# A change to a kernel

A Trainium2 kernel in raw Bass. Each change is traced through the code before it is run; then its result is given, and at the end why.

## The inputs

From the reference program:

~~~python
kernel_name = 'mk_gnn_resnorm_d1_gnn_r8_8cd8c2'
_drawn_inputs = setup_inputs
def setup_inputs(seed: int=0):
    np.random.seed(seed)
    _w = jnp.asarray
    def _rec_inputs():
        import jax
        import jax.numpy as jnp
        _gk = jax.random.key(seed)
        x = -0.000202 + 1 * jax.random.normal(jax.random.fold_in(_gk, 1), (6250, 128), jnp.float32)
        _s = jax.random.randint(jax.random.fold_in(_gk, 2), (100000,), 0, 6250, jnp.int32)
        _d = jax.random.randint(jax.random.fold_in(_gk, 3), (100000,), 0, 6250, jnp.int32)
        _loop = jnp.arange(6250, dtype=jnp.int32)
        src = jnp.concatenate([_s, _d, _loop])
        dst = jnp.concatenate([_d, _s, _loop])
        _o = jnp.argsort(dst, stable=True)
        src = src[_o]
        dst = dst[_o]
        edge_attr_128 = -6.47781e-05 + 0.999943 * jax.random.normal(jax.random.fold_in(_gk, 11), (206250, 128), jnp.float32)
        return (x, src, dst, edge_attr_128)
    x, src, dst, edge_attr_128 = _rec_inputs()
    def _L0_gnn_setup():
        import jax, jax.numpy as jnp
        import numpy as np
        N_NODES = 6250
        N_EDGES = 200000
        F = 128
        UNITS = 128
        def leaky_relu2(x):
            return jnp.where(x > 0, x, 0.2 * x)
        def glorot(key, shape):
            lim = np.sqrt(6.0 / (shape[0] + shape[1]))
            return jax.random.uniform(key, shape, jnp.float32, -lim, lim)
        key = jax.random.key(seed)
        ks = jax.random.split(key, 8)
        node = jax.random.normal(ks[0], (N_NODES, F), jnp.float32)
        edge = jax.random.normal(ks[1], (N_EDGES, F), jnp.float32)
        edge_index = jax.random.randint(ks[2], (N_EDGES, 2), 0, N_NODES, jnp.int64)
        W_lin = glorot(ks[3], (F, UNITS))
        b_lin = jnp.zeros((UNITS,), jnp.float32)
        W_att = glorot(ks[4], (2 * F, UNITS))
        b_att = jnp.zeros((UNITS,), jnp.float32)
        w_alpha = glorot(ks[5], (UNITS, 1))
        return {'node': node, 'edge': edge, 'edge_index': edge_index, 'W_lin': W_lin, 'b_lin': b_lin, 'W_att': W_att, 'b_att': b_att, 'w_alpha': w_alpha}
    _L0_gnn_all = _L0_gnn_setup()
    _L0_gnn_in = {k: v for k, v in _L0_gnn_all.items() if k in ('W_lin', 'b_lin', 'W_att', 'b_att', 'w_alpha')}
    del _L0_gnn_all
    return {'x': x, 'src': src, 'dst': dst, 'edge_attr_128': edge_attr_128, 'L0_gnn_W_lin': _L0_gnn_in['W_lin'], 'L0_gnn_b_lin': _L0_gnn_in['b_lin'], 'L0_gnn_W_att': _L0_gnn_in['W_att'], 'L0_gnn_b_att': _L0_gnn_in['b_att'], 'L0_gnn_w_alpha': _L0_gnn_in['w_alpha']}
def setup_inputs(seed=0):
    import zlib
    import numpy as np
    out = dict(_drawn_inputs(seed))
    spreads = {'L0_gnn_b_lin': (0.0, 0.1), 'L0_gnn_b_att': (0.0, 0.8)}
    factors = {}
    for name, (base, spread) in spreads.items():
        noise = np.random.default_rng([zlib.crc32(name.encode()), seed]).standard_normal(out[name].shape)
        drawn = base * np.exp(spread * noise) if base else spread * noise
        out[name] = jnp.asarray(drawn.astype(out[name].dtype))
    for name, factor in factors.items():
        out[name] = (out[name] * factor).astype(out[name].dtype)
    return out
~~~

## The kernel

This version passes the check below. Parts that the changes do not touch are left out, as marked.

~~~python
from contextlib import ExitStack
import concourse.bass as bass
from concourse import mybir
F32 = mybir.dt.float32
BF16 = mybir.dt.bfloat16
I32 = mybir.dt.int32
U16 = mybir.dt.uint16
ALU = mybir.AluOpType
ACT = mybir.ActivationFunctionType
AX_X = mybir.AxisListType.X
P = 128
BIG = float(2.0 ** 100)
LOW = float(2.0 ** 90)
EPS = 1e-5
SLOPE = 0.2
def gnn_kernel(nc, x, src, dst, w_lin, b_lin, w_att, b_att, w_alpha, out):
    N, F = x.shape
    E = src.shape[0]
    NB = -(-N // P)
    TAIL = N - (NB - 1) * P
    T = -(-E // P)
    FULL = E // T
    REST = E - FULL * T
    WIDTH = 2048
    PIECE = WIDTH // 2
    LOCAL = WIDTH.bit_length() - 1
    PHASES = LOCAL + P.bit_length() - 1
    SROWS = E // WIDTH
    SREST = E - SROWS * WIDTH
    C = 4
    CHUNK = C * P
    PER = 4
    UNIT = CHUNK // PER
    NUNITS = (E + NB * (UNIT - 1)) // UNIT
    NCH = -(-NUNITS // PER)
    SLOTS = 14
    AHEAD = 4
    U = 8
    HALF = U // 2
    R = 2 * F + 1
    BODIES = (NCH - AHEAD - 1) // U
    PAD_ROW = NB * P
    PAD_PLACES = NB * (UNIT - 1)
    PROWS = -(-PAD_PLACES // WIDTH)
    PC = PROWS * WIDTH // P
    EDGE_ROWS = SROWS + 1
    SENDER_BITS = 13
    MARK = 1 << 30
# ... lines 49 to 52 left out
    RUNS = 2 * (PHASES - LOCAL)
    def phase_of(run):
        return LOCAL + (run + 1) // 2
# ... lines 56 to 64 left out
    PAD_AT = ends_in[0]
    assert starts_in[0] == PAD_AT == 0
    table = nc.dram_tensor("qv_table", [NB * P + 1, 2 * F], F32, kind="Internal").ap()
    pads_dram = nc.dram_tensor("pads", [P, PC], F32, kind="Internal").ap()
    blocks_dram = nc.dram_tensor("unit_blocks", [1, SLOTS * P], I32, kind="Internal").ap()
    with ExitStack() as ctx:
        def sb(name, shape, dt):
            return ctx.enter_context(nc.sbuf_tensor(name, shape, dt))
        def psum(name, shape, dt):
            return ctx.enter_context(nc.psum_tensor(name, shape, dt))
        def sem(name):
            return ctx.enter_context(nc.semaphore(name))
        identf = sb("identf", [P, P], F32)
        identb = sb("identb", [P, P], BF16)
        other = sb("other", [P, P], BF16)
        part_f = sb("part_f", [P, 1], F32)
        onesf = sb("onesf", [P, P], F32)
        part_i = sb("part_i", [P, 1], I32)
        bit_i = sb("bit_i", [P, LOCAL], I32)
        sign_of = sb("sign_of", [P, PHASES - LOCAL], F32)
        past_edges = sb("past_edges", [P, 1], F32)
        tail_sign = sb("tail_sign", [P, 1], F32)
        x_sb = sb("x_sb", [P, NB, F], F32)
        w3 = sb("w3", [P, 3 * F], F32)
        bias3 = sb("bias3", [1, 3 * F], F32)
# ... lines 90 to 94 left out
        xT = sb("xT", [P, 2, P], F32)
        qv_out = sb("qv_out", [P, 2, 2 * F], F32)
        parts_mem = sb("parts_mem", [P, NB * 3 * F], BF16)
        sums = sb("sums", [P, NB, F + 1], F32)
        keys_i = sb("keys_i", [P, 2, WIDTH], I32)
        keys = keys_i[:].bitcast(F32)
        recv_mem = sb("recv_mem", [P, SLOTS * P], I32)
        recv, blocks_all = recv_mem[:, 0:T], recv_mem
        lanes = sb("lanes", [P, WIDTH], BF16)
        lane_rows = sb("lane_rows", [P, WIDTH], BF16)
        block_of, counting = lanes[:, 0:T], lane_rows[:, 0:T]
        signs = sb("signs", [P, NB + 1], F32)
        thresholds = sb("thresholds", [P, NB + 1], F32)
        block_i = sb("block_i", [P, NB + 1], I32)
        sign_sums = sb("sign_sums", [P, NB + 1], F32)
        twice = sb("twice", [P, NB], F32)
        edges_of = sb("edges_of", [P, NB], F32)
        nb_f = sb("nb_f", [P, NB], F32)
        nb_i = sb("nb_i", [P, NB], I32)
        ends = sb("ends", [P, NB], F32)
# ... lines 115 to 118 left out
        pad_up = sb("pad_up", [P, PC], F32)
        pad_turn = sb("pad_turn", [P, PC], F32)
        pad_sign = sb("pad_sign", [P, PC], F32)
        pad_block = sb("pad_block", [P, 2, PC], F32)
        unit_i = sb("unit_i", [P, SLOTS], I32)
        unit_no = sb("unit_no", [P, SLOTS], F32)
        passed = sb("passed", [P, SLOTS, NB], F32)
        blk_f = sb("blk_f", [P, SLOTS], F32)
        blk_i = sb("blk_i", [P, SLOTS], I32)
        senders = sb("senders", [P, WIDTH], I32)
        lane_bits = keys_i[:, 1 - ends_in[-1], :]
        blocks = sb("blocks", [1, SLOTS * P], I32)
        fresh = sb("fresh", [P, SLOTS * P], F32)
        peaks = sb("peaks", [P, 1 + SLOTS * P], F32)
        index = sb("index", [P, U, C], I32)
        rows = sb("rows", [P, U, C, R], F32)
        onehotT = sb("onehotT", [P, 4, CHUNK], BF16)
        leaky = sb("leaky", [P, 2, CHUNK], F32)
        unit_low = sb("unit_low", [P, PER], F32)
# ... lines 138 to 140 left out
        recip = sb("recip", [P, NB], F32)
        offset = sb("offset", [P, NB], F32)
        spare = keys.rearrange("p a w -> p (a w)")
        weightsT = spare[:, 0:2 * CHUNK].rearrange("p (s e) -> p s e", s=2)
        weights = spare[:, 2 * CHUNK:4 * CHUNK].rearrange("p (s e) -> p s e", s=2)
        sloped = spare[:, 4 * CHUNK:6 * CHUNK].rearrange("p (s e) -> p s e", s=2)
        stats = spare[:, 0:6 * NB].rearrange("p (b s) -> p b s", s=6)
        moments = spare[:, 6 * NB:8 * NB].rearrange("p (b s) -> p b s", s=2)
        turned_ps = psum("turned_ps", [P, WIDTH], F32)
        lane_rows_ps = turned_ps[:, 0:2 * CHUNK].bitcast(BF16)
        spread_ps = turned_ps[:, 0:CHUNK]
        weights_ps = turned_ps[:, CHUNK:2 * CHUNK]
        totals = turned_ps[:, 3 * CHUNK:4 * CHUNK]
        unit_sums_ps = turned_ps[:, 2 * CHUNK:4 * CHUNK].rearrange("p (i c) -> p i c", i=PER)[:, :, 0:F + 1]
        hidden_ps = psum("hidden_ps", [P, 2, CHUNK], F32)
        masked_ps = psum("masked_ps", [P, 2, CHUNK], F32)
        p_parts = parts_mem[:].rearrange("p (b s f) -> p b s f", s=3, f=F)
        elu_work = parts_mem[:].bitcast(F32)[:, 0:NB * F].rearrange("p (b f) -> p b f", f=F)
        p_f32 = sums[:, :, 0:F]
        senders_at = senders[:].rearrange("q (c p) -> q p c", p=P)
        lanes_at = lanes[:].rearrange("q (c p) -> q p c", p=P)
        filled = sem("filled")
        consts = sem("consts")
        consts_v = sem("consts_v")
# ... lines 165 to 176 left out
        run_done = sem("run_done")
# ... lines 178 to 190 left out
        pad_row_ready = sem("pad_row_ready")
        pad_stored = sem("pad_stored")
        w_cols_ready = sem("w_cols_ready")
        unpacked = sem("unpacked")
        lessened = sem("lessened")
        split = sem("split")
        indexed = sem("indexed")
        gathered = [sem(f"gathered{r}") for r in range(U)]
        lanes_ready = sem("lanes_ready")
        lane_rows_ps_done = sem("lane_rows_ps_done")
        lane_rows_ready = sem("lane_rows_ready")
        fresh_ready = sem("fresh_ready")
        spread_done = sem("spread_done")
        onehotT_ready = sem("onehotT_ready")
        hidden_done = sem("hidden_done")
        sloped_ready = sem("sloped_ready")
        leaky_ready = sem("leaky_ready")
        masked_done = sem("masked_done")
        ones_ready = sem("ones_ready")
        unit_low_ready = sem("unit_low_ready")
        new_low_ready = sem("new_low_ready")
        old_low_ready = sem("old_low_ready")
# ... lines 213 to 230 left out
        PAIRS_X = NB // 2
        assert NB % 2 == 1
        SLICES = PHASES - LOCAL
        BY = NB // SLICES
        LEAD = 2
        FILLS = 10
        assert SLICES * BY == NB
        SPLITS = [[(0, 0), (1, 0)], [(2, 0), (0, 1)], [(3, 0), (1, 1)], [(4, 0), (5, 0), (2, 1)],
                  [(6, 0), (3, 1), (4, 1)], [(5, 1), (6, 1)]]
        ALL_SPLITS = sum(len(step) for step in SPLITS)
        assert len(SPLITS) == PHASES - LOCAL - 1 and ALL_SPLITS == 2 * SLICES
        BATCHES = [(0, 3), (3, 6), (6, 7)]
        LAST_V = 3
        assert BATCHES[-1][1] * BY == NB
        def chunks(eng, step, of_half=None):
            def body(i, n):
                for j in range(n):
                    if of_half is None:
                        step(i, j)
                    else:
                        if j % HALF == 0:
                            of = of_half(i, j)
                        step(i, j, of[j % HALF * PER:(j % HALF + 1) * PER])
# ... lines 254 to 257 left out
        def blocks_of(engine, i, first, n):
            return nc.values_load_multi_w_load_instructions(
                blocks[:, bass.ds((i * U + first) * PER, n * PER)], engines=(engine,), min_val=0, max_val=NB - 1,
                skip_runtime_bounds_check_because="they are counts of blocks, clamped to NB - 1")[1]
        def place(i, j):
            return i * (U // C) + j // C, j % C * C
        def past(k, n):
            return not isinstance(k, int) or k >= n
        def real(k):
            return not isinstance(k, int) or k < NCH
        block = ctx.enter_context(nc.Block())
        @block.sync
        def _(sp):
            LAST = 96
            sp.dma_start(recv[0:LAST, :], src[0:LAST * T].rearrange("(p c) -> p c", c=T)).then_inc(edges_in, 16)
            for s, a in enumerate((src, dst)):
                sp.dma_start(keys_i[0:LAST, s, :],
                             a[0:LAST * WIDTH].rearrange("(p c) -> p c", c=WIDTH)).then_inc(edges_in, 16)
            sp.wait_ge(filled, 2)
            sp.dma_start(recv[LAST:FULL, :], src[LAST * T:FULL * T].rearrange("(p c) -> p c", c=T)).then_inc(edges_in, 16)
            sp.dma_start(recv[FULL:FULL + 1, 0:REST],
                         src[FULL * T:E].rearrange("(p c) -> p c", p=1)).then_inc(edges_in, 16)
            for s, a in enumerate((src, dst)):
                sp.dma_start(keys_i[LAST:SROWS, s, :],
                             a[LAST * WIDTH:SROWS * WIDTH].rearrange("(p c) -> p c", c=WIDTH)).then_inc(edges_in, 16)
                sp.dma_start(keys_i[SROWS:SROWS + 1, s, 0:SREST],
                             a[SROWS * WIDTH:E].rearrange("(p c) -> p c", p=1)).then_inc(edges_in, 16)
            sp.wait_ge(filled, 4)
            sp.dma_start(w3[:, 0:F], w_att[0:F, :]).then_inc(weights_in, 16)
            sp.dma_start(w3[:, F:2 * F], w_att[F:2 * F, :]).then_inc(weights_in, 16)
            sp.dma_start(w3[:, 2 * F:3 * F], w_lin).then_inc(weights_in, 16)
            sp.dma_start(bias3[0:1, 0:F], b_att.rearrange("(a d) -> a d", a=1)).then_inc(weights_in, 16)
            sp.dma_start(bias3[0:1, 2 * F:3 * F], b_lin.rearrange("(a d) -> a d", a=1)).then_inc(weights_in, 16)
            sp.dma_start(w_row[:], w_alpha.rearrange("d a -> a d")).then_inc(weights_in, 16)
            sp.dma_start(w_col[:], w_alpha).then_inc(weights_in, 16)
            sp.dma_start(x_sb[:, 0:NB - 1, :],
                         x[0:(NB - 1) * P, :].rearrange("(b p) f -> p b f", p=P)).then_inc(x_in, 16)
            sp.dma_start(x_sb[0:TAIL, NB - 1, :], x[(NB - 1) * P:N, :]).then_inc(x_in, 16)
            def store_rows(b, j):
                sp.wait_ge(qv_ready, b + 1)
                sp.dma_start(table[bass.ds(b * P, P), :], qv_out[:, j, :]).then_inc(qv_stored[j], 16)
            with sp.Fori(0, PAIRS_X) as i:
                for j in (0, 1):
                    store_rows(i * 2 + j, j)
            store_rows(NB - 1, 0)
            sp.wait_ge(pad_row_ready, 3)
            sp.dma_start(table[PAD_ROW:PAD_ROW + 1, :], pad_row[:]).then_inc(pad_stored, 16)
            sp.wait_ge(blk_ready, 1)
            sp.dma_start(blocks_dram.rearrange("a (p g) -> (a p) g", g=SLOTS), blk_i[:]).then_inc(blk_stored, 16)
            sp.wait_ge(blk_stored, 16)
            sp.dma_start(blocks[:], blocks_dram).then_inc(blk_loaded, 16)
            sp.dma_start(blocks_all[:], blocks_dram.to_broadcast([P, SLOTS * P])).then_inc(blk_loaded, 16)
            for first, end in BATCHES:
                last = min(end * BY, NB - LAST_V)
                sp.wait_ge(normed_a, last)
                sp.dma_start(out[first * BY * P:last * P, :].rearrange("(b p) f -> p b f", p=P),
                             x_sb[:, first * BY:last, :]).then_inc(stored, 16)
            sp.wait_ge(normed_v, LAST_V)
            sp.dma_start(out[(NB - LAST_V) * P:(NB - 1) * P, :].rearrange("(b p) f -> p b f", p=P),
                         x_sb[:, NB - LAST_V:NB - 1, :]).then_inc(stored, 16)
            sp.dma_start(out[(NB - 1) * P:N, :], x_sb[0:TAIL, NB - 1, :]).then_inc(stored, 16)
            sp.wait_ge(qv_stored[0], 16 * (PAIRS_X + 1))
            sp.wait_ge(qv_stored[1], 16 * PAIRS_X)
            sp.wait_ge(stored, 16 * (len(BATCHES) + 2))
        @block.gpsimd
        def _(pool):
            g = nc.gpsimd
            g.iota(block_i[:], pattern=[[1, NB + 1]], base=0, channel_multiplier=0).then_inc(consts, 1)
            g.iota(part_i[:], pattern=[[0, 1]], base=0, channel_multiplier=1).then_inc(consts, 1)
            g.iota(pad_i[:], pattern=[[1, PC]], base=0, channel_multiplier=PC).then_inc(consts, 1)
            g.iota(unit_i[:], pattern=[[1, SLOTS]], base=0, channel_multiplier=SLOTS).then_inc(consts, 1)
            pool.wait_ge(filled, 7)
            for t, one in ((identf, 1.0), (identb, 1.0), (other, 0.0)):
                g.affine_select(out=t[:], in_=t[:], compare_op=ALU.not_equal, fill=one, base=0,
                                pattern=[[-1, P]], channel_multiplier=1).then_inc(consts, 1)
            pool.wait_ge(pads_ready, 1)
            g.dma_start(pads_dram, pad_turn[:]).then_inc(pads_stored, 16)
            pool.wait_ge(pads_stored, 16)
            g.dma_start(keys[EDGE_ROWS:EDGE_ROWS + PROWS, PAD_AT, :],
                        pads_dram.rearrange("p c -> (p c)").rearrange("(q w) -> q w", w=WIDTH)).then_inc(pads_in, 16)
            pool.wait_ge(split, 1 + ALL_SPLITS)
            g.memset(sums[:], 0.0).then_inc(cleared, 1)
            pool.wait_ge(qv_stored[0], 16 * (PAIRS_X + 1))
            pool.wait_ge(qv_stored[1], 16 * PAIRS_X)
            pool.wait_ge(pad_stored, 16)
            def gather(i, j):
                k = i * U + j
                pool.wait_ge(indexed, k + 1)
                if past(k, U):
                    pool.wait_ge(chunk_sums_done, k - U + 1)
                pool.nop(nofuse=True)
                for c in range(C):
                    g.indirect_dma_start(
                        out=rows[:, j, c, 0:2 * F], out_offset=None, in_=table,
                        in_offset=bass.IndirectOffsetOnAxis(ap=index[:, j, c:c + 1], axis=0),
                    ).then_inc(gathered[j], 16)
            chunks(pool, gather)
        @block.scalar
        def _(act):
            a = nc.scalar
            act.wait_ge(prepared, 2)
            act.wait_ge(consts_v, 3)
            def count_pass(b):
                act.wait_ge(signed, b + 1)
                at = bass.ds(b + 1, 1)
                a.activation(counting, block_of, ACT.Sign, bias=thresholds[:, at],
                             accum_out=signs[:, at]).then_inc(signed, 1)
            act.wait_ge(x_in, 32)
            def stage_x(b, j):
                if past(b, 2):
                    act.wait_ge(xT_ps, b - 1)
                a.activation(x_turn[:, j, :], x_sb[:, bass.ds(b, 1), :].rearrange("p a f -> p (a f)"),
                             ACT.Copy).then_inc(x_staged, 1)
            def copy_xT(b, j):
                act.wait_ge(xT_ps, b + 1)
                a.activation(xT[:, j, :], masked_ps[:, j, 0:P], ACT.Copy).then_inc(xT_ready, 1)
            def copy_pqv(b, j, round):
                act.wait_ge(pqv_ps, b + 1)
                a.activation(p_f32[:, bass.ds(b, 1), :].rearrange("p a f -> p (a f)"),
                             hidden_ps[:, j, 0:F], ACT.Copy).then_inc(p_ready, 1)
                if past(b, 2):
                    act.wait_ge(qv_stored[j], round * 16)
                a.activation(qv_out[:, j, :], hidden_ps[:, j, F:3 * F], ACT.Copy).then_inc(qv_ready, 1)
# ... lines 381 to 403 left out
            def piece_out(run, h):
# ... lines 405 to 410 left out
                else:
# ... lines 412 to 415 left out
                    a.activation(outs[:, :, 1, :], ins[:, :, 1, :], ACT.Identity, scale=-1.0).then_inc(turn_out, 1)
            act.wait_ge(p_ready, NB)
            a.activation(p_parts[:, :, 0, :], p_f32, ACT.Copy).then_inc(split, 1)
            lessenings = 0
            for run in range(RUNS - 1):
                for h in (0, 1):
                    piece_out(run, h)
                if run % 2:
                    for s, part in SPLITS[run // 2]:
                        lessenings += 1
                        act.wait_ge(lessened, lessenings)
                        at = slice(s * BY, (s + 1) * BY)
                        a.activation(p_parts[:, at, part + 1, :], p_f32[:, at, :], ACT.Copy).then_inc(split, 1)
            def stage_index(i, j):
                k, r, rounds = i * U + j, j % U, i + j // U
                row, c = place(i, j)
                if past(k, U):
                    act.wait_ge(gathered[r], rounds * (16 * C))
                a.activation(index[:, r, :], senders_at[:, bass.ds(row, 1), c:c + C].rearrange("p a c -> p (a c)"),
                             ACT.Copy).then_inc(indexed, 1)
            def slope(k, j):
                act.wait_ge(hidden_done, k + 1)
                if past(k, 2):
                    act.wait_ge(leaky_ready, k - 1)
                a.activation(sloped[:, j % 2, :], hidden_ps[:, j % 2, :], ACT.Copy, scale=SLOPE).then_inc(sloped_ready, 1)
            def weigh(k, j):
                if past(k, 2):
                    act.wait_ge(weights_done, k - 1)
                act.wait_ge(new_low_ready, k + 1)
                for i in range(PER):
                    unit = slice(i * UNIT, (i + 1) * UNIT)
                    last = a.activation(weightsT[:, j % 2, unit], masked_ps[:, j % 2, unit], ACT.Exp,
                                        bias=peaks[:, bass.ds(k * PER + i + 1, 1)])
                last.then_inc(weightsT_ready, 1)
                act.wait_ge(growth_ready, k + 1)
                if past(k, 2):
                    act.wait_ge(sums_ready, (k - 1) * PER)
                a.activation(shrink[:, j % 2, :], growth[:, j % 2, :], ACT.Exp).then_inc(shrink_ready, 1)
            def copy_weights(k, j):
                act.wait_ge(weights_done, k + 1)
                if past(k, 2):
                    act.wait_ge(chunk_sums_done, k - 1)
                a.activation(weights[:, j % 2, :], weights_ps, ACT.Copy).then_inc(weights_ready, 1)
            act.wait_ge(unpacked, 1)
            for k in range(U):
                stage_index(0, k)
            act.wait_ge(lane_rows_ps_done, 1)
            a.activation(lane_rows[:], lane_rows_ps, ACT.Copy).then_inc(lane_rows_ready, 1)
            for k in range(4):
                if k >= 2:
                    weigh(k - 2, k - 2)
                slope(k, k)
            copy_weights(0, 0)
            stage_index(0, U)
            def step(i, j):
                k = i * U + j
                if real(k + 2):
                    weigh(k + 2, j + 2)
                if real(k + 1):
                    copy_weights(k + 1, j + 1)
                if real(k + 4):
                    slope(k + 4, j + 4)
                if real(k + U + 1):
                    stage_index(i, j + U + 1)
            chunks(act, step)
            for g in range(SLICES):
                at = slice(g * BY, (g + 1) * BY)
                act.wait_ge(divided, g + 1)
                a.activation(elu_work[:, at, :], sums[:, at, 0:F], ACT.Exp).then_inc(exp_done, 1)
            for n, (first, end) in enumerate(BATCHES):
                at = slice(first * BY, end * BY)
                act.wait_ge(spread, 3 * n + 1)
                a.activation(recip[:, at], recip[:, at], ACT.Sqrt).then_inc(sqrt_done, 1)
                act.wait_ge(spread, 3 * n + 3)
                for b in range(first * BY, min(end * BY, NB - LAST_V)):
                    a.activation(x_sb[:, b, :], x_sb[:, b, :], ACT.Identity, scale=recip[:, b:b + 1],
                                 bias=offset[:, b:b + 1]).then_inc(normed_a, 1)
        @block.tensor
        def _(pe):
            t = nc.tensor
            pe.wait_ge(consts, 7)
            pe.wait_ge(filled, FILLS)
            pe.wait_ge(weights_in, 7 * 16)
            def turn_x(b, j):
                if past(b, 2):
                    pe.wait_ge(xT_ready, b - 1)
                pe.wait_ge(x_staged, b + 1)
                t.transpose(masked_ps[:, j, 0:P], x_turn[:, j, :], identf[:]).then_inc(xT_ps, 1)
            def project(b, j):
                pe.wait_ge(xT_ready, b + 1)
                if past(b, 2):
                    pe.wait_ge(qv_ready, b - 1)
                t.matmul(hidden_ps[:, j, 0:3 * F], xT[:, j, :], w3[:], start=True, stop=False)
                t.matmul(hidden_ps[:, j, 0:3 * F], onesf[0:1, :], bias3[:], start=False, stop=True).then_inc(pqv_ps, 1)
            turn_x(0, 0)
            turn_x(1, 1)
            project(0, 0)
            def table_pairs(first, end):
                with pe.Fori(first, end) as i:
                    for j in (0, 1):
                        turn_x(i * 2 + j, j)
                        project(i * 2 + j - 1, 1 - j)
# ... lines 518 to 521 left out
            pe.wait_ge(signed, NB + 1)
            t.matmul(totals[:, 0:NB + 1], onesf[:], signs[:], start=True, stop=True).then_inc(totals_ps, 1)
            pe.wait_ge(pads_in, 16)
            for run in range(RUNS - 1):
                for h in (0, 1):
                    pe.wait_ge(run_done, 2 * run + h + 1)
                    if run:
                        pe.wait_ge(turn_out, 2 * run + h - 1)
                    for at in range(h * PIECE, (h + 1) * PIECE, P):
                        mm = t.transpose(turned_ps[:, at:at + P], keys[:, ends_in[run], at:at + P], identf[:])
                    mm.then_inc(turned, 1)
            pe.wait_ge(lanes_ready, 1)
            pe.wait_ge(run_done, 2 * RUNS)
            for at in range(0, WIDTH, P):
                mm = t.transpose(lane_rows_ps[:, at:at + P], lanes[:, at:at + P], identb[:])
            mm.then_inc(lane_rows_ps_done, 1)
            pe.wait_ge(lane_rows_ready, 1)
            def spread_lanes(i, j):
                k = i * U + j
                row, c = place(i, j)
                if past(k, 1):
                    pe.wait_ge(onehotT_ready, k)
                t.matmul(spread_ps, identb[:, bass.ds(row, 1)].to_broadcast([P, P]), lane_rows[:, c * P:c * P + CHUNK],
                         start=True, stop=True).then_inc(spread_done, 1)
            def hidden(k, j, rounds, of):
                pe.wait_ge(onehotT_ready, k + 1)
                if past(k, 2):
                    pe.wait_ge(leaky_ready, k - 1)
                pe.wait_ge(gathered[j % U], rounds * (16 * C))
                whole = hidden_ps[:, j % 2, :]
                for i in range(PER):
                    unit = slice(i * UNIT, (i + 1) * UNIT)
                    t.matmul(whole[:, unit], rows[:, j % U, i, 0:F], identf[:], is_transpose=True,
                             start=True, stop=False, skip_group_check=True)
                    for s in range(3):
                        mm = t.matmul(whole[:, unit], p_parts[:, bass.ds(of[i], 1), s, :].rearrange("p a f -> p (a f)"),
                                      onehotT[:, j % 4, unit], start=False, stop=(s == 2), skip_group_check=True)
                mm.then_inc(hidden_done, 1)
            def mask(k, j):
                pe.wait_ge(leaky_ready, k + 1)
                if past(k, 2):
                    pe.wait_ge(weightsT_ready, k - 1)
                whole = masked_ps[:, j % 2, :]
                t.matmul(whole, other[:], onehotT[:, j % 4, :], start=True, stop=False)
                t.matmul(whole, w_cols[:], leaky[:, j % 2, :], start=False, stop=True).then_inc(masked_done, 1)
            def turn_weights(k, j):
                pe.wait_ge(weightsT_ready, k + 1)
                if past(k, 1):
                    pe.wait_ge(weights_ready, k)
                for c in range(C):
                    mm = t.transpose(weights_ps[:, c * P:(c + 1) * P], weightsT[:, j % 2, c * P:(c + 1) * P], identf[:])
                mm.then_inc(weights_done, 1)
            def chunk_sums(k, j):
                pe.wait_ge(weights_ready, k + 1)
                pe.wait_ge(ones_ready, k + 1)
                if past(k, 1):
                    pe.wait_ge(sums_ready, k * PER)
                for c in range(C):
                    mm = t.matmul(unit_sums_ps[:, c, :], weights[:, j % 2, c * P:(c + 1) * P],
                                  rows[:, j % U, c, F:R], start=True, stop=True)
                mm.then_inc(chunk_sums_done, 1)
            pe.wait_ge(blk_loaded, 32)
            pe.wait_ge(split, 1 + ALL_SPLITS)
            pe.wait_ge(w_cols_ready, 1)
            early = blocks_of(mybir.EngineType.PE, 0, 0, 4)
            spread_lanes(0, 0)
            for k in range(4):
                spread_lanes(0, k + 1)
                hidden(k, k, 1, early[k * PER:(k + 1) * PER])
                if k >= 1:
                    mask(k - 1, k - 1)
            turn_weights(0, 0)
            def step(i, j, ahead):
                k = i * U + j
                if real(k + 5):
                    spread_lanes(i, j + 5)
                chunk_sums(k, j)
                if real(k + 1):
                    turn_weights(k + 1, j + 1)
                if real(k + 4):
                    hidden(k + 4, j + 4, i + 1 + (j + 4) // U, ahead)
                if real(k + 3):
                    mask(k + 3, j + 3)
            chunks(pe, step, lambda i, j: blocks_of(mybir.EngineType.PE, i, j + AHEAD, HALF))
        @block.vector
        def _(dve):
            v = nc.vector
            v.memset(recv[96:P, REST:], NB * P).then_inc(filled, 1)
            v.memset(keys_i[96:P, :, :], PAD_ROW).then_inc(filled, 1)
            v.memset(x_sb[:, NB - 1, :], 0.0).then_inc(filled, 1)
            v.memset(bias3[:], 0.0).then_inc(filled, 1)
            v.memset(identf[:], 0.0).then_inc(filled, 1)
            v.memset(identb[:], 0.0).then_inc(filled, 1)
            v.memset(other[:], -BIG).then_inc(filled, 1)
            v.memset(onesf[:], 1.0).then_inc(filled, 1)
            v.memset(pad_row[:], 0.0).then_inc(filled, 1)
            v.memset(peaks[:, 0:1], 0.5 * BIG).then_inc(filled, 1)
            dve.wait_ge(consts, 4)
            v.tensor_copy(part_f[:], part_i[:]).then_inc(consts_v, 1)
            v.tensor_copy(unit_no[:], unit_i[:]).then_inc(consts_v, 1)
            v.tensor_scalar(thresholds[:], block_i[:], -1.0, 0.5, ALU.mult, ALU.add).then_inc(consts_v, 1)
            v.memset(signs[:, 0:1], float(T)).then_inc(signed, 1)
            for j in range(PHASES - LOCAL):
                v.tensor_scalar(bit_i[:, j:j + 1], part_i[:], j, 1, ALU.arith_shift_right,
                                ALU.bitwise_and).then_inc(consts_v, 1)
            v.tensor_scalar(past_edges[:], part_i[:], float(EDGE_ROWS), -2.0, ALU.is_ge, ALU.mult).then_inc(consts_v, 1)
            dve.wait_ge(consts_v, 4 + PHASES - LOCAL)
            v.tensor_scalar(sign_of[:], bit_i[:, 0:PHASES - LOCAL], -2.0, 1.0, ALU.mult, ALU.add).then_inc(consts_v, 1)
            v.tensor_tensor(tail_sign[:], past_edges[:], bit_i[:, 0:1], ALU.mult).then_inc(consts_v, 1)
            dve.wait_ge(consts_v, 6 + PHASES - LOCAL)
            v.tensor_scalar(tail_sign[:], tail_sign[:], 1.0, None, ALU.add).then_inc(consts_v, 1)
            dve.wait_ge(edges_in, 144)
            v.tensor_scalar(recv, recv, P.bit_length() - 1, None, ALU.arith_shift_right).then_inc(prepared, 1)
            dve.wait_ge(prepared, 1)
            v.tensor_copy(block_of, recv).then_inc(prepared, 1)
            v.tensor_scalar(keys_i[:, 0, :], keys_i[:, 0, :], SENDER_BITS, MARK, ALU.logical_shift_left,
                            ALU.bitwise_or).then_inc(prepared, 1)
            dve.wait_ge(prepared, 3)
            v.tensor_tensor(keys_i[:, 0, :], keys_i[:, 0, :], keys_i[:, 1, :], ALU.bitwise_or).then_inc(prepared, 1)
            dve.wait_ge(prepared, 4)
            dve.wait_ge(consts_v, 7 + PHASES - LOCAL)
            v.tensor_scalar(keys[96:P, 0, :], keys[96:P, 0, :], tail_sign[96:P, :], None, ALU.mult).then_inc(prepared, 1)
            dve.wait_ge(prepared, 5)
            dve.wait_ge(weights_in, 7 * 16)
            dve.wait_ge(filled, FILLS)
            v.tensor_scalar(pad_row[:, 0:F], w_row[:], 0.0, -2.0 * LOW, ALU.is_gt, ALU.mult).then_inc(pad_row_ready, 1)
            dve.wait_ge(pad_row_ready, 1)
            v.tensor_scalar(pad_row[:, 0:F], pad_row[:, 0:F], LOW, None, ALU.add).then_inc(pad_row_ready, 2)
            v.tensor_scalar(w_cols[:], onesf[:], w_col[:], None, ALU.mult).then_inc(w_cols_ready, 1)
            def make_padding():
                dve.wait_ge(totals_ps, 1)
# ... lines 653 to 655 left out
                dve.wait_ge(based, 2)
                v.tensor_scalar(edges_of[:], twice[:], 0.5, None, ALU.mult).then_inc(based, 1)
                v.tensor_scalar(nb_i[:], twice[:], 0.5, float(UNIT - 1), ALU.mult, ALU.add).then_inc(based, 1)
                dve.wait_ge(based, 4)
                v.tensor_scalar(nb_i[:], nb_i[:], UNIT.bit_length() - 1, None, ALU.arith_shift_right).then_inc(based, 1)
                dve.wait_ge(based, 5)
                v.tensor_copy(nb_f[:], nb_i[:]).then_inc(based, 1)
# ... lines 663 to 688 left out
                def passes(b, i):
                    dve.wait_ge(pad_steps, b + 7)
                    v.scalar_tensor_tensor(out=pad_block[:, i, :], in0=pad_up[:], scalar=need_ends[:, bass.ds(b, 1)],
                                           in1=pad_block[:, i, :], op0=ALU.is_ge, op1=ALU.add).then_inc(pad_steps, 1)
# ... lines 693 to 704 left out
            def find_fresh():
                dve.wait_ge(blk_loaded, 32)
                v.memset(fresh[:, 0:1], 0.5 * BIG).then_inc(fresh_ready, 1)
                v.tensor_tensor(fresh[:, 1:], blocks_all[:, 1:], blocks_all[:, :SLOTS * P - 1],
                                ALU.not_equal).then_inc(fresh_ready, 1)
                dve.wait_ge(fresh_ready, 2)
                v.tensor_scalar(fresh[:, 1:], fresh[:, 1:], 1.5 * BIG, -BIG, ALU.mult, ALU.add).then_inc(fresh_ready, 1)
                dve.wait_ge(fresh_ready, 3)
            def split_p(step):
                dve.wait_ge(split, 1 + sum(len(x) for x in SPLITS[:step]))
                for s, part in SPLITS[step]:
                    at = slice(s * BY, (s + 1) * BY)
                    v.tensor_tensor(p_f32[:, at, :], p_f32[:, at, :], p_parts[:, at, part, :],
                                    ALU.subtract).then_inc(lessened, 1)
            def compare(src, dst, dist):
                ins, outs = [x.rearrange("p (m t d) -> p m t d", t=2, d=dist) for x in (src, dst)]
                a, b = ins[:, :, 0, :], ins[:, :, 1, :]
                v.tensor_tensor(outs[:, :, 0, :], a, b, ALU.min)
                return v.tensor_tensor(outs[:, :, 1, :], a, b, ALU.max)
            def compare_groups(src, dst, dist, group, r):
                ins, outs = [x.rearrange("p (g r m t d) -> p g r m t d", r=2, m=group // (2 * dist), t=2, d=dist)
                             for x in (src, dst)]
                a, b = ins[:, :, r, :, 0, :], ins[:, :, r, :, 1, :]
                v.tensor_tensor(outs[:, :, r, :, r, :], a, b, ALU.min)
                return v.tensor_tensor(outs[:, :, r, :, 1 - r, :], a, b, ALU.max)
# ... lines 730 to 768 left out
            for run in range(1, RUNS):
                phase, now = phase_of(run), starts_in[run]
                if run % 2:
# ... lines 772 to 774 left out
                    with dve.Fori(0, 2) as h:
                        side = [keys[:, n, bass.ds(h * PIECE, PIECE)] for n in (now, 1 - now)]
                        dve.wait_ge(turn_out, h + (2 * (run - 1) + 1))
                        for n in range(stages):
                            for i, r in enumerate(groups):
# ... lines 780 to 782 left out
                                last = compare(*args) if r is None else compare_groups(*args, 1 << stages, r)
                                last.then_inc(run_done if n == stages - 1 and r != 0 else compared, 1)
                    done += 2 * each
                    if run == RUNS - 1:
                        dve.wait_ge(run_done, 2 * RUNS)
                        now = (now + stages) % 2
                        for stage in range(LOCAL - 1, UNIT.bit_length() - 2, -1):
# ... lines 790 to 800 left out
            bits = keys_i[:, ends_in[-1], :]
            v.tensor_scalar(senders[:], bits, (1 << SENDER_BITS) - 1, None, ALU.bitwise_and).then_inc(unpacked, 1)
            v.tensor_scalar(lane_bits, bits, SENDER_BITS, P - 1, ALU.arith_shift_right, ALU.bitwise_and).then_inc(unpacked, 1)
            dve.wait_ge(unpacked, 2)
            v.tensor_scalar(lanes[:], senders[:], float(PAD_ROW), float(P), ALU.is_ge, ALU.mult).then_inc(unpacked, 1)
            dve.wait_ge(unpacked, 3)
            v.tensor_tensor(lanes[:], lanes[:], lane_bits, ALU.add).then_inc(lanes_ready, 1)
            dve.wait_ge(lanes_ready, 1)
            dve.wait_ge(blk_loaded, 32)
            dve.wait_ge(cleared, 1)
            def make_onehot(k, j):
                dve.wait_ge(spread_done, k + 1)
                if past(k, 4):
                    dve.wait_ge(masked_done, k - 3)
                v.tensor_scalar(onehotT[:, j % 4, :], spread_ps, part_f[:], None, ALU.is_equal).then_inc(onehotT_ready, 1)
            def leaky_relu(k, j):
                dve.wait_ge(sloped_ready, k + 1)
                if past(k, 2):
                    dve.wait_ge(masked_done, k - 1)
                v.tensor_tensor(leaky[:, j % 2, :], hidden_ps[:, j % 2, :], sloped[:, j % 2, :],
                                ALU.max).then_inc(leaky_ready, 1)
            def mark_ones(i, j):
                k = i * U + j
                row, c = place(i, j)
                if past(k, U):
                    dve.wait_ge(chunk_sums_done, k - U + 1)
                v.tensor_scalar(rows[:, j % U, :, 2 * F], lanes_at[:, bass.ds(row, 1), c:c + C].rearrange("p a c -> p (a c)"),
                                float(P), None, ALU.is_lt).then_inc(ones_ready, 1)
            def lowest(k, j):
                dve.wait_ge(masked_done, k + 1)
                if past(k, 1):
                    dve.wait_ge(new_low_ready, k)
                v.tensor_reduce(unit_low[:], masked_ps[:, j % 2, :].rearrange("p (i e) -> p i e", i=PER), AX_X,
                                ALU.max, negate=True).then_inc(unit_low_ready, 1)
            def new_peaks(k, j):
                dve.wait_ge(unit_low_ready, k + 1)
                if past(k, 1):
                    dve.wait_ge(new_low_ready, k)
                v.tensor_tensor_scan(peaks[:, bass.ds(k * PER + 1, PER)], fresh[:, bass.ds(k * PER, PER)], unit_low[:],
                                     peaks[:, bass.ds(k * PER, 1)], ALU.max, ALU.min).then_inc(new_low_ready, 1)
            def old_peaks(k, j):
                dve.wait_ge(new_low_ready, k + 1)
                if past(k, 1):
                    dve.wait_ge(growth_ready, k)
                v.tensor_tensor(old_low[:], peaks[:, bass.ds(k * PER, PER)], fresh[:, bass.ds(k * PER, PER)],
                                ALU.max).then_inc(old_low_ready, 1)
            def grow(k, j):
                dve.wait_ge(old_low_ready, k + 1)
                if past(k, 2):
                    dve.wait_ge(shrink_ready, k - 1)
                v.tensor_tensor(growth[:, j % 2, :], peaks[:, bass.ds(k * PER + 1, PER)], old_low[:],
                                ALU.subtract).then_inc(growth_ready, 1)
            def add_sums(k, j, i, of):
                dve.wait_ge(chunk_sums_done, k + 1)
                dve.wait_ge(shrink_ready, k + 1)
                if past(k, 1) or i:
                    dve.wait_ge(sums_ready, k * PER + i)
                at = sums[:, bass.ds(of[i], 1), :].rearrange("p a f -> p (a f)")
                v.scalar_tensor_tensor(out=at, in0=at, scalar=shrink[:, j % 2, i:i + 1], in1=unit_sums_ps[:, i, :],
                                       op0=ALU.mult, op1=ALU.add).then_inc(sums_ready, 1)
            make_onehot(0, 0)
            for k in range(4):
                make_onehot(k + 1, k + 1)
                if k >= 1:
                    leaky_relu(k - 1, k - 1)
                if k >= 2:
                    lowest(k - 2, k - 2)
                    new_peaks(k - 2, k - 2)
                    old_peaks(k - 2, k - 2)
                    mark_ones(0, k - 2)
                    grow(k - 2, k - 2)
            def step(i, j, of):
                k = i * U + j
                if real(k + 2):
                    lowest(k + 2, j + 2)
                    new_peaks(k + 2, j + 2)
                if real(k + 5):
                    make_onehot(k + 5, j + 5)
                if real(k + 3):
                    leaky_relu(k + 3, j + 3)
                if real(k + 2):
                    old_peaks(k + 2, j + 2)
                    mark_ones(i, j + 2)
                    grow(k + 2, j + 2)
                for n in range(PER):
                    add_sums(k, j, n, of)
            chunks(dve, step, lambda i, j: blocks_of(mybir.EngineType.DVE, i, j, HALF))
            dve.wait_ge(sums_ready, NCH * PER)
            v.tensor_scalar(recip[:], sums[:, :, F], 1e-12, None, ALU.max).then_inc(finish, 1)
            dve.wait_ge(finish, 1)
            v.reciprocal(recip[:], recip[:]).then_inc(finish, 1)
            dve.wait_ge(finish, 2)
            for g in range(SLICES):
                at = slice(g * BY, (g + 1) * BY)
                n = sums[:, at, 0:F]
                v.tensor_tensor(n, n, recip[:, at].unsqueeze(2).to_broadcast([P, BY, F]), ALU.mult).then_inc(divided, 1)
            dve.wait_ge(x_less, 1)
            for n, (first, end) in enumerate(BATCHES):
# ... lines 899 to 916 left out
                dve.wait_ge(measured, 2 * end)
                v.tensor_scalar(recip[:, at], moments[:, at, 1], EPS, None, ALU.add).then_inc(spread, 1)
                dve.wait_ge(sqrt_done, n + 1)
                v.reciprocal(recip[:, at], recip[:, at]).then_inc(spread, 1)
                dve.wait_ge(spread, 3 * n + 2)
                v.scalar_tensor_tensor(out=offset[:, at], in0=moments[:, at, 0], scalar=-1.0, in1=recip[:, at],
# ... lines 923 to 926 left out
_INS = ["x", "src", "dst", "L0_gnn_W_lin", "L0_gnn_b_lin", "L0_gnn_W_att", "L0_gnn_b_att", "L0_gnn_w_alpha"]
def kernel(**inputs):
# ... lines 929 to 934 left out
    for name in _INS:
        a = _np.ascontiguousarray(inputs[name])
        arrays[f"in_{name}"] = a
        args.append(nc.dram_tensor(f"in_{name}", a.shape, _mybir.dt.from_np(a.dtype), kind="ExternalInput").ap())
    shape = inputs["x"].shape
    args.append(nc.dram_tensor("out_0", shape, F32, kind="ExternalOutput").ap())
# ... lines 941 to 944 left out
~~~

## The check

Each version is built for the chip and then run in the instruction-level simulator with its race detector on. The run must end, and the outputs must be finite and agree with the reference within bounds. A version can fail by a data race, a semaphore race, a deadlock, NaN or inf, wrong values, a read of memory that it has not written, or a refusal by the build. The simulator fills memory that was never written with NaN and refuses most reads of bytes that still belong to an earlier tile. The race detector takes semaphore waits and drains, with what follows from them, as order. Queue order serves between TensorE's matmuls and transposes, except in the row-tile case below; on another engine it does not order a compute instruction's write after an earlier compute instruction's read, whatever the distance. It also counts as data races, when nothing orders them, two engines on one PSUM bank and 32-partition quadrant, reads included; two matmuls from different row tiles of one tiling mode into one bank and quadrant; and two Pool instructions in which different Q7 cores both read or both write the same 16 partitions, the cores being counted from each operand's start partition. A wait on an engine's compute instruction covers its earlier compute instructions. Most reads of SBUF or PSUM bytes last written under another tensor's name are refused, padding included.

## Change 1, to the kernel above

~~~diff
--- before.py
+++ after.py
@@ -77,7 +77,8 @@
         identf = sb("identf", [P, P], F32)
         identb = sb("identb", [P, P], BF16)
         other = sb("other", [P, P], BF16)
-        part_f = sb("part_f", [P, 1], F32)
+        lane_i = sb("lane_i", [P, P], I32)
+        lane = sb("lane", [P, P], BF16)
         onesf = sb("onesf", [P, P], F32)
         part_i = sb("part_i", [P, 1], I32)
         bit_i = sb("bit_i", [P, LOCAL], I32)
@@ -101,8 +102,10 @@
         recv_mem = sb("recv_mem", [P, SLOTS * P], I32)
         recv, blocks_all = recv_mem[:, 0:T], recv_mem
         lanes = sb("lanes", [P, WIDTH], BF16)
-        lane_rows = sb("lane_rows", [P, WIDTH], BF16)
-        block_of, counting = lanes[:, 0:T], lane_rows[:, 0:T]
+        onehot = sb("onehot", [P, 2, C, P], BF16)
+        senders = sb("senders", [P, WIDTH], I32)
+        counting = senders[:].bitcast(BF16)[:, 0:T]
+        block_of = lanes[:, 0:T]
         signs = sb("signs", [P, NB + 1], F32)
         thresholds = sb("thresholds", [P, NB + 1], F32)
         block_i = sb("block_i", [P, NB + 1], I32)
@@ -125,7 +128,6 @@
         passed = sb("passed", [P, SLOTS, NB], F32)
         blk_f = sb("blk_f", [P, SLOTS], F32)
         blk_i = sb("blk_i", [P, SLOTS], I32)
-        senders = sb("senders", [P, WIDTH], I32)
         lane_bits = keys_i[:, 1 - ends_in[-1], :]
         blocks = sb("blocks", [1, SLOTS * P], I32)
         fresh = sb("fresh", [P, SLOTS * P], F32)
@@ -147,8 +149,7 @@
         stats = spare[:, 0:6 * NB].rearrange("p (b s) -> p b s", s=6)
         moments = spare[:, 6 * NB:8 * NB].rearrange("p (b s) -> p b s", s=2)
         turned_ps = psum("turned_ps", [P, WIDTH], F32)
-        lane_rows_ps = turned_ps[:, 0:2 * CHUNK].bitcast(BF16)
-        spread_ps = turned_ps[:, 0:CHUNK]
+        onehotT_ps = turned_ps[:, 0:CHUNK].bitcast(BF16)
         weights_ps = turned_ps[:, CHUNK:2 * CHUNK]
         totals = turned_ps[:, 3 * CHUNK:4 * CHUNK]
         unit_sums_ps = turned_ps[:, 2 * CHUNK:4 * CHUNK].rearrange("p (i c) -> p i c", i=PER)[:, :, 0:F + 1]
@@ -197,10 +198,9 @@
         indexed = sem("indexed")
         gathered = [sem(f"gathered{r}") for r in range(U)]
         lanes_ready = sem("lanes_ready")
-        lane_rows_ps_done = sem("lane_rows_ps_done")
-        lane_rows_ready = sem("lane_rows_ready")
         fresh_ready = sem("fresh_ready")
-        spread_done = sem("spread_done")
+        onehot_ready = sem("onehot_ready")
+        onehotT_done = sem("onehotT_done")
         onehotT_ready = sem("onehotT_ready")
         hidden_done = sem("hidden_done")
         sloped_ready = sem("sloped_ready")
@@ -322,6 +322,7 @@
         @block.gpsimd
         def _(pool):
             g = nc.gpsimd
+            g.iota(lane_i[:], pattern=[[1, P]], base=0, channel_multiplier=0).then_inc(consts, 1)
             g.iota(block_i[:], pattern=[[1, NB + 1]], base=0, channel_multiplier=0).then_inc(consts, 1)
             g.iota(part_i[:], pattern=[[0, 1]], base=0, channel_multiplier=1).then_inc(consts, 1)
             g.iota(pad_i[:], pattern=[[1, PC]], base=0, channel_multiplier=PC).then_inc(consts, 1)
@@ -456,12 +457,17 @@
                 if past(k, 2):
                     act.wait_ge(chunk_sums_done, k - 1)
                 a.activation(weights[:, j % 2, :], weights_ps, ACT.Copy).then_inc(weights_ready, 1)
+            def copy_onehotT(k, j):
+                act.wait_ge(onehotT_done, k + 1)
+                if past(k, 4):
+                    act.wait_ge(masked_done, k - 3)
+                a.activation(onehotT[:, j % 4, :], onehotT_ps[:, 0:CHUNK], ACT.Copy).then_inc(onehotT_ready, 1)
             act.wait_ge(unpacked, 1)
             for k in range(U):
                 stage_index(0, k)
-            act.wait_ge(lane_rows_ps_done, 1)
-            a.activation(lane_rows[:], lane_rows_ps, ACT.Copy).then_inc(lane_rows_ready, 1)
+            copy_onehotT(0, 0)
             for k in range(4):
+                copy_onehotT(k + 1, k + 1)
                 if k >= 2:
                     weigh(k - 2, k - 2)
                 slope(k, k)
@@ -469,6 +475,8 @@
             stage_index(0, U)
             def step(i, j):
                 k = i * U + j
+                if real(k + 5):
+                    copy_onehotT(k + 5, j + 5)
                 if real(k + 2):
                     weigh(k + 2, j + 2)
                 if real(k + 1):
@@ -493,7 +501,7 @@
         @block.tensor
         def _(pe):
             t = nc.tensor
-            pe.wait_ge(consts, 7)
+            pe.wait_ge(consts, 8)
             pe.wait_ge(filled, FILLS)
             pe.wait_ge(weights_in, 7 * 16)
             def turn_x(b, j):
@@ -530,19 +538,13 @@
                     for at in range(h * PIECE, (h + 1) * PIECE, P):
                         mm = t.transpose(turned_ps[:, at:at + P], keys[:, ends_in[run], at:at + P], identf[:])
                     mm.then_inc(turned, 1)
-            pe.wait_ge(lanes_ready, 1)
-            pe.wait_ge(run_done, 2 * RUNS)
-            for at in range(0, WIDTH, P):
-                mm = t.transpose(lane_rows_ps[:, at:at + P], lanes[:, at:at + P], identb[:])
-            mm.then_inc(lane_rows_ps_done, 1)
-            pe.wait_ge(lane_rows_ready, 1)
-            def spread_lanes(i, j):
-                k = i * U + j
-                row, c = place(i, j)
+            def turn_onehot(k, j):
+                pe.wait_ge(onehot_ready, k + 1)
                 if past(k, 1):
                     pe.wait_ge(onehotT_ready, k)
-                t.matmul(spread_ps, identb[:, bass.ds(row, 1)].to_broadcast([P, P]), lane_rows[:, c * P:c * P + CHUNK],
-                         start=True, stop=True).then_inc(spread_done, 1)
+                for c in range(C):
+                    mm = t.transpose(onehotT_ps[:, c * P:(c + 1) * P], onehot[:, j % 2, c, :], identb[:])
+                mm.then_inc(onehotT_done, 1)
             def hidden(k, j, rounds, of):
                 pe.wait_ge(onehotT_ready, k + 1)
                 if past(k, 2):
@@ -584,9 +586,9 @@
             pe.wait_ge(split, 1 + ALL_SPLITS)
             pe.wait_ge(w_cols_ready, 1)
             early = blocks_of(mybir.EngineType.PE, 0, 0, 4)
-            spread_lanes(0, 0)
+            turn_onehot(0, 0)
             for k in range(4):
-                spread_lanes(0, k + 1)
+                turn_onehot(k + 1, k + 1)
                 hidden(k, k, 1, early[k * PER:(k + 1) * PER])
                 if k >= 1:
                     mask(k - 1, k - 1)
@@ -594,7 +596,7 @@
             def step(i, j, ahead):
                 k = i * U + j
                 if real(k + 5):
-                    spread_lanes(i, j + 5)
+                    turn_onehot(k + 5, j + 5)
                 chunk_sums(k, j)
                 if real(k + 1):
                     turn_weights(k + 1, j + 1)
@@ -616,8 +618,8 @@
             v.memset(onesf[:], 1.0).then_inc(filled, 1)
             v.memset(pad_row[:], 0.0).then_inc(filled, 1)
             v.memset(peaks[:, 0:1], 0.5 * BIG).then_inc(filled, 1)
-            dve.wait_ge(consts, 4)
-            v.tensor_copy(part_f[:], part_i[:]).then_inc(consts_v, 1)
+            dve.wait_ge(consts, 5)
+            v.tensor_copy(lane[:], lane_i[:]).then_inc(consts_v, 1)
             v.tensor_copy(unit_no[:], unit_i[:]).then_inc(consts_v, 1)
             v.tensor_scalar(thresholds[:], block_i[:], -1.0, 0.5, ALU.mult, ALU.add).then_inc(consts_v, 1)
             v.memset(signs[:, 0:1], float(T)).then_inc(signed, 1)
@@ -808,11 +810,14 @@
             dve.wait_ge(lanes_ready, 1)
             dve.wait_ge(blk_loaded, 32)
             dve.wait_ge(cleared, 1)
-            def make_onehot(k, j):
-                dve.wait_ge(spread_done, k + 1)
-                if past(k, 4):
-                    dve.wait_ge(masked_done, k - 3)
-                v.tensor_scalar(onehotT[:, j % 4, :], spread_ps, part_f[:], None, ALU.is_equal).then_inc(onehotT_ready, 1)
+            def make_onehot(i, j):
+                k = i * U + j
+                row, c = place(i, j)
+                if past(k, 2):
+                    dve.wait_ge(onehotT_done, k - 1)
+                v.tensor_tensor(onehot[:, j % 2], lane[:].unsqueeze(1).to_broadcast([P, C, P]),
+                                lanes_at[:, bass.ds(row, 1), c:c + C].rearrange("p a c -> p (a c)").unsqueeze(2).to_broadcast([P, C, P]),
+                                ALU.is_equal).then_inc(onehot_ready, 1)
             def leaky_relu(k, j):
                 dve.wait_ge(sloped_ready, k + 1)
                 if past(k, 2):
@@ -860,7 +865,7 @@
                                        op0=ALU.mult, op1=ALU.add).then_inc(sums_ready, 1)
             make_onehot(0, 0)
             for k in range(4):
-                make_onehot(k + 1, k + 1)
+                make_onehot(0, k + 1)
                 if k >= 1:
                     leaky_relu(k - 1, k - 1)
                 if k >= 2:
@@ -875,7 +880,7 @@
                     lowest(k + 2, j + 2)
                     new_peaks(k + 2, j + 2)
                 if real(k + 5):
-                    make_onehot(k + 5, j + 5)
+                    make_onehot(i, j + 5)
                 if real(k + 3):
                     leaky_relu(k + 3, j + 3)
                 if real(k + 2):
~~~

### Trace

1. The diff, hunk by hunk.
- SBUF: `part_f` goes; `lane_i` [128,128] I32 and `lane` [128,128] BF16 come.
- `lane_rows` goes; `onehot` [128,2,4,128] BF16 comes; `senders` moves up; `counting` becomes a BF16 view of `senders`.
- The old `senders` line goes.
- PSUM: `onehotT_ps = turned_ps[:, 0:CHUNK].bitcast(BF16)`, bank 0 of `turned_ps`, 1024 bf16 columns.
- Semaphores: `onehot_ready` and `onehotT_done` replace three.
- Pool: one more iota, on `consts`.
- ACT: `copy_onehotT` is added to prologue and `step`; the `lane_rows` copy goes.
- PE: `consts` 7 to 8; the lane transposes go, with their waits on `lanes_ready`, `run_done`, `lane_rows_ready`; `turn_onehot` replaces `spread_lanes`.
- DVE: `consts` 4 to 5, `lane` is filled, `make_onehot(i, j)` writes `onehot`.

2. Counts on `consts`. Pool now increments for five iotas and three `affine_select`, 8 in all. `dve.wait_ge(consts, 5)` covers the iotas, `lane_i` among them; `pe.wait_ge(consts, 8)` covers `identb`. The `lane` copy takes the place of the `part_f` copy on `consts_v`, so those counts stand, and `dve.wait_ge(consts_v, 4 + PHASES - LOCAL)` orders it before `make_onehot`. The new iota writes a tensor that its Pool neighbours do not touch.

3. Space. Removed: 4096 B of `lane_rows` and `part_f`. Added: 512 + 256 + 2048 = 2816 B. The total shrinks.

4. `counting` inside `senders`. ACT writes it in `count_pass`; DVE writes `senders` whole at the end of the sort. Is that write ordered? PE has `pe.wait_ge(signed, NB + 1)` before the `totals` matmul and the run transposes; ACT copies the runs out after its count passes, and DVE holds `dve.wait_ge(turn_out, h + (2 * (run - 1) + 1))`. A wait on an ACT instruction covers the earlier ones, so the chain closes it. The tensor name is the same for both views.

5. Values. Old: `lane_rows[p, c*128+q] = lanes[q, c*128+p]`; the spread picked partition `row`, so column cc*128+q of chunk k held `lanes[q, (c+cc)*128+row]`, compared with the partition number. New: `lanes_at[q, row, c+cc] = lanes[q, (c+cc)*128+row]`, so `onehot[q, slot, cc, m]` is 1 where that lane equals m. Transposing each cc gives `onehotT_ps[m, cc*128+q]`, the same matrix. For k = 5: `place(0, 5)` gives row 1, c 4; for i = 3, j = 7 + 5 = 12: k = 36, row 6 + 3 = 9, c 0, equal to 36 // 4 and 36 % 4. Pad lanes of 128 or more match no m. Values 0 to 255 are exact in bf16. Slots use j % 2 and j % 4, which equal k % 2 and k % 4 as U = 8.

6. Legality. The DVE operands are both SBUF, 4-D, start at partition 0; a source with step 0 repeats. The Trainium skill, "PSUM — Partial Sum Buffer", states that a PE transpose writes the input dtype, two 2-byte slots per word, and lands correctly with unit step, even runs and 4-byte starts. The runs are 128 elements at byte offsets 0, 256, 512, 768, all in one bank. ACT reads bf16 from PSUM at offset 0, only the 512 columns written, and writes bf16 to SBUF.

7. First write to bank 0 after the removed waits. The last earlier readers are ACT's `piece_out` (PSUM side partly left out). `turn_onehot(0)` waits `onehot_ready >= 1`; `make_onehot(0, 0)` follows `dve.wait_ge(turn_out, ...)` for the last run and `dve.wait_ge(lanes_ready, 1)`. So all turn copies precede the transposes. The same chain replaces the removed `run_done` wait for banks 1 to 3: `turn_weights(0)` and `chunk_sums(0)` come after `turn_onehot(0)` on PE. The removed `lane_rows_ready` wait guarded only the removed ACT copy: its read of `lane_rows_ps` and its write of `lane_rows`.

8. What the removed ACT wait `lane_rows_ps_done` carried. It ordered ACT's writes of `sloped`, `weightsT`, `weights` (views of `keys`) after DVE's unpacking reads of `bits` and `lane_bits`. Now `copy_onehotT(0, 0)` waits `onehotT_done >= 1`, which follows `onehot_ready >= 1`, which follows `lanes_ready >= 1`; `slope(0)` also waits `hidden_done >= 1`. The order survives.

9. The new three-stage ring.
- `onehot` slot k % 2: DVE write k waits `onehotT_done >= k - 1`, the end of `turn_onehot(k - 2)`, its last reader. PE read waits `onehot_ready >= k + 1`.
- Bank 0: PE write k waits `onehotT_ready >= k`, copy k − 1 done; ACT read waits `onehotT_done >= k + 1`. No other engine touches bank 0 in the loop; `weights_ps` is bank 1, `unit_sums_ps` banks 2 and 3.
- `onehotT` slot k % 4: ACT write waits `masked_done >= k - 3`, `mask(k - 4)`, which follows `hidden(k - 4)` on PE. `hidden(k)` waits `onehotT_ready >= k + 1`; `mask(k)` comes later on PE.
Each semaphore has one incrementing engine, once per chunk.

10. Prologue by hand. DVE makes 0 and 1; PE turns 0; ACT copies 0; PE turns 1, then `hidden(0)`; ACT copies 1, `slope(0)`. DVE makes 2 (needs 1), `leaky(0)`; PE turns 2, `hidden(1)`, `mask(0)`; ACT copies 2, `slope(1)`. DVE makes 3, `leaky(1)`, the peaks of 0; PE turns 3, `hidden(2)`, `mask(1)`; ACT copies 3, `weigh(0)`, `slope(2)`. DVE makes 4 (needs `onehotT_done >= 3`), `leaky(2)`; PE turns 4, `hidden(3)`, `mask(2)`, `turn_weights(0)`; ACT copies 4 (`masked_done >= 1`), `weigh(1)`, `slope(3)`, `copy_weights(0)`. The next ACT line, `stage_index(0, U)`, needs only `gathered[0]`. No cycle.

11. Steady step k: does the extra hop close a cycle? PE begins with `turn_onehot(k+5)`, needing DVE's `make_onehot(k+5)` of step k and ACT's copy k+4 of step k−1. DVE's step k begins with `lowest(k+2)`, needing `mask(k+2)` from PE step k−1, and DVE step k−1 ended with `add_sums(k−1)`, needing `chunk_sums(k−1)` from PE step k−1 and the shrink of `weigh(k−1)`. `make_onehot(k+5)` needs turn k+3, from step k−2. ACT's copy k+5 needs turn k+5 and `mask(k+1)`. `weigh(k+2)` needs DVE step k's `new_peaks` and `grow(k+2)`; `grow(k+2)` sits behind `leaky(k+3)`, needing `slope(k+3)` from ACT step k−1. PE's `hidden(k+4)` needs `leaky(k+2)` of step k−1. Could ACT step k−1 be stuck on PE step k? `stage_index(k+U)` waits for gather k, long done. For k = 0 and k = 8 all needs point to earlier positions.

12. Tail. NUNITS = (206250 + 49·127) // 128 = 1659, NCH = 415, BODIES = 410 // 8 = 51. The last dynamic trip makes up to chunk 407 + 5 = 412, row 103 < 128. The tail of `chunks` is left out; all three engines guard with the same `real(k + 5)`, so counts end at 415 together.

13. Weighing. Counts, values, aliases and waits close, most of them on printed lines. The riskiest new access is PE's write of bank 0 against ACT's read of it, closed by `pe.wait_ge(onehotT_ready, k)` and `act.wait_ge(onehotT_done, k + 1)`. What remains is the builder's handling of the broadcast dynamic operand. The forecast is a pass.

Verdict before the run: it passes the check (chance of passing: 85 in 100).

### Result

The version passed the check. It also gave the right result on a Trainium2 chip.

## Why change 1 passed

A near version failed with a data race:

~~~text
PsumBankConflict: PSUM bank conflict (core 0): Activation READ(turned_ps) and the earlier PE WRITE(turned_ps) both use PSUM bank 0, partitions 0-31, and nothing orders them: the earlier instruction is PE instruction #364 and engine Activation is only synchronized with PE instructions through #360.
Prior Instruction I-1922 :  PE Matmult out=[dt.bfloat16@turned_ps_set+896:[[4096, 128], [1, 128]]] in=[dt.bfloat16@identb_set:[[128, 128], [1, 128]], dt.bfloat16@onehot_set+896:[[1024, 128], [1, 128]]] start_tensor_calc=True stop_tensor_calc=True is_transpose=True tile_size=(128, 128) tile_position=(0, 0)  update:S[onehotT_done]++1
[cut]
~~~

From that version to this one:

~~~diff
--- before.py
+++ after.py
@@ -150,5 +150,5 @@
         moments = spare[:, 6 * NB:8 * NB].rearrange("p (b s) -> p b s", s=2)
         turned_ps = psum("turned_ps", [P, WIDTH], F32)
-        onehotT_ps = turned_ps[:, 0:CHUNK].bitcast(BF16).rearrange("p (s c) -> p s c", s=2)
+        onehotT_ps = turned_ps[:, 0:CHUNK].bitcast(BF16)
         weights_ps = turned_ps[:, CHUNK:2 * CHUNK]
         totals = turned_ps[:, 3 * CHUNK:4 * CHUNK]
@@ -462,5 +462,5 @@
                 if past(k, 4):
                     act.wait_ge(masked_done, k - 3)
-                a.activation(onehotT[:, j % 4, :], onehotT_ps[:, j % 2, :], ACT.Copy).then_inc(onehotT_ready, 1)
+                a.activation(onehotT[:, j % 4, :], onehotT_ps[:, 0:CHUNK], ACT.Copy).then_inc(onehotT_ready, 1)
             act.wait_ge(unpacked, 1)
             for k in range(U):
@@ -541,8 +541,8 @@
             def turn_onehot(k, j):
                 pe.wait_ge(onehot_ready, k + 1)
-                if past(k, 2):
-                    pe.wait_ge(onehotT_ready, k - 1)
+                if past(k, 1):
+                    pe.wait_ge(onehotT_ready, k)
                 for c in range(C):
-                    mm = t.transpose(onehotT_ps[:, j % 2, c * P:(c + 1) * P], onehot[:, j % 2, c, :], identb[:])
+                    mm = t.transpose(onehotT_ps[:, c * P:(c + 1) * P], onehot[:, j % 2, c, :], identb[:])
                 mm.then_inc(onehotT_done, 1)
             def hidden(k, j, rounds, of):
~~~

The fragile place is PSUM bank 0 of `turned_ps`, which PE writes in `turn_onehot` and ACT reads in `copy_onehotT`. The rule comes from the Trainium skill, "PSUM — Partial Sum Buffer": two engines on one bank and quadrant collide even at different addresses, so the guard goes by bank. This version lets the engines take turns. `pe.wait_ge(onehotT_ready, k)` holds turn k until copy k − 1 has finished, and `act.wait_ge(onehotT_done, k + 1)` holds copy k until turn k has finished.

The near version split the 1024 bf16 columns into two slots of 512. Each is 1024 bytes, so both lie in one 2 KiB bank. PE waited only for `onehotT_ready >= k - 1`, from k = 2 on, so turn 1 needed no copy. The message shows this: I-1922 writes `turned_ps_set+896` = 512 + 3·128, the last transpose into slot 1, and increments `onehotT_done`. ACT is synchronized through #360, four PE instructions before #364, one turn earlier. Only turns 0 and 1 stand back to back on PE, so the pair is copy 0 against turn 1. The bytes are disjoint but the bank is shared. That page says such an overlap on trn2 raises `PSUM_COLLISION` and mostly gives readers wrong data; no chip run of the near version is shown.

The trace in hindsight. The forecast was right. Step 9 decided it: it named both waits on bank 0, and the near version failed where the PE wait is loosened.

Step 6 is false in one detail: it calls the DVE operands 4-D, but `onehot[:, j % 2]` and both broadcast inputs of `make_onehot` have the three dims `[P, C, P]`. The verdict did not rest on it.

Steps 7 and 12 rested on left-out lines: `piece_out`, and the tail of `chunks`. The run settles those and the doubt of step 13 about the broadcast dynamic operand, which built and gave right values, also on a chip.

To carry over. When a PSUM staging buffer between PE and another engine is added or double-buffered, work out each slot's byte range against the 2 KiB banks. If the slots share a bank and quadrant, PE's write of one slot and the other engine's read of the other must be ordered; here PE's write waits for the previous read to finish, as with a single slot.
